# A change to a kernel

A Trainium2 kernel in raw Bass. Each change is traced through the code before it is run; then its result is given, and at the end why.

## The inputs

From the reference program:

~~~python
kernel_name = 'mk_flamingo_gated_d1_seqx_r4_f0c29f'
~~~

The reference program's inputs, by name, type and shape:

~~~text
x: float32 [64, 128, 512]
ctx_2048: float32 [64, 128, 512]
g_xattn: float32 [1]
g_ffn: float32 [1]
L0_xattn_Wh: float32 [4, 128, 128]
L0_xattn_wg_w: float32 [512, 512]
L0_xattn_wo_w: float32 [512, 512]
L0_xattn_gn_gamma: float32 [512]
L0_xattn_gn_beta: float32 [512]
L0_ffn_gate_w: float32 [1408, 512]
L0_ffn_up_w: float32 [1408, 512]
L0_ffn_down_w: float32 [512, 1408]
L0_ffn_gate_s: float32 [1408]
L0_ffn_up_s: float32 [1408]
L0_ffn_down_s: float32 [512]
~~~

## The kernel

This version passes the check below. Parts that the changes do not touch are left out, as marked.

~~~python
import numpy as np
import concourse.bass as bass
from concourse import mybir
from contextlib import ExitStack
B, S, D, H, HD, NI = 64, 128, 512, 4, 128, 11
INTER = NI * 128
NG = B // 4
LATE = B - 4
NS = 8
NP = (NG - NS) // 2
SEMAPHORES = (
# ... lines 12 to 18 stand in the diff
    + ["p1", "p2", "p3", "p4", "p5", "p6", "p7", "p1c", "p5c", "sa", "sb", "oph", "hsh"]
    + ["sand", "opt", "opl", "oplp", "hsl", "u2", "c12", "c21", "c22", "ha", "hb"]
# ... lines 21 to 27 stand in the diff
        self.engine, self.s, self.seen = engine, s, {}
    def wait_ge(self, name, value):
        if self.seen.get(name, 0) < value:
            self.seen[name] = value
            self.engine.wait_ge(self.s[name], value)
def ctl(g, h):
    return 4 * g + h - 1
# ... lines 35 to 41 stand in the diff
    return len(PARTS) * m + n + 1
# ... lines 43 to 48 left out
def gated_layer(nc, x, ctx_t, wh, wh_t, wg, wo, gate_t, up_t, down_t, cols, rows, decay, eye, out):
    f32, f32r, u32, i32 = mybir.dt.float32, mybir.dt.float32r, mybir.dt.uint32, mybir.dt.int32
# ... lines 51 to 53 left out
    stack = ExitStack()
    with stack:
        def sb(name, shape, dt=f32):
            return stack.enter_context(nc.sbuf_tensor(name, shape, dt))
        def f(ap):
            return ap.bitcast(f32)
        at = {}
        def placed(name, shape, dt=f32):
            at[name] = -(-nc.sbuf_base // 32) * 32
            return sb(name, shape, dt)
        def over(name, base, kib, shape, dt=f32):
            return nc.alloc_sbuf_tensor_at(name, shape, dt, offset=at[base] + int(1024 * kib))
# ... lines 66 to 68 left out
        wgs = [xreg[:, 2048 * i:2048 * i + 2048].rearrange("p (k n) -> p k n", k=4) for i in range(2)]
# ... lines 70 to 74 left out
        tbuf = misc[:, 0:1024].rearrange("p (t n) -> p t n", t=2)
        wyt = [placed(f"wyt{i}", [128, 4, 256], f32r) for i in range(2)]
        turned = [placed(f"turned{i}", [128, 4, 256]) for i in range(2)]
        down = xreg[:, 0:NI * 512].rearrange("p (i n) -> p i n", i=NI)
        a_sb = [placed(f"a{i}", [128, 512], f32r) for i in range(2)]
        xbuf = placed("xbuf", [128, 2, 512])
# ... lines 81 to 86 left out
        xnt = [[part(16 * b + 8 * i, 512, k=4) for i in range(2)] for b in range(2)]
# ... lines 88 to 101 left out
        xr = placed("xr", [128, 8, 512])
# ... lines 103 to 110 stand in the diff
        mv = sb("mv", [128, 8, 2])
        rs = sb("rs", [128, 8])
        st2 = sb("st2", [128, 4, 6])
        mv2 = sb("mv2", [128, 8, 2])
# ... lines 115 to 126 stand in the diff
        fb = over("fb", "reg", 60, [128, 2, 4, 256])
        hall = over("hall", "reg", 0, [128, NI, 1024])
        hsp = [[over(f"hsp{b}{part}", "wyt0", 11 * b + 5.5 * part, [128, NI, 128], f32r) for part in range(2)] for b in range(2)]
        wbuf = [over(f"wbuf{i}", *place, [128, 2, 7, 128], f32r) for i, place in enumerate((("reg", 52), ("raw", 0), ("xr", 0)))]
        p1b = [over(f"p1b{i}", "xn", 2 * i, [128, 512]) for i in range(2)]
# ... lines 132 to 138 stand in the diff
        ptb = stack.enter_context(nc.psum_tensor("ptb", [128, 4, 128], f32))
# ... lines 140 to 146 stand in the diff
        wy_s = nc.dram_tensor("wy_scratch", [2, 128, D], f32, kind="Internal").ap()
        x2_s = nc.dram_tensor("x2_scratch", [B // 2, 2, 128, D], f32, kind="Internal").ap()
# ... lines 149 to 170 left out
        def down_bank(t):
            if t < 4 * NS:
                return banks[2 * ((15 * (t // 4) + 11 + t % 4) % 2)]
            return py(t)
# ... lines 175 to 178 left out
        def bank_y(t):
            return of_ps(0, 1) if t in (1, 3) else ptb[:, :, :]
# ... lines 181 to 184 left out
        def pw(t):
            return pyb[:, :] if t < LATE else banks[2 + t % 2]
# ... lines 187 to 192 left out
        def wyt_of(t):
# ... lines 194 to 199 stand in the diff
            return x2t[i][:, :, 256 * (q % 2):256 * (q % 2) + 256]
        s = {name: stack.enter_context(nc.semaphore(f"s_{name}")) for name in SEMAPHORES}
        block = stack.enter_context(nc.Block())
        @block.sync
        def _(e):
# ... lines 205 to 219 left out
            def v_store(t):
                p.wait_ge("vev", t + 1)
# ... lines 222 to 228 stand in the diff
                at = 1408 * (c - 8) + 704 * half
                e.dma_start(stg[:, :], down_flat[:, at:at + 704]).then_inc(s["lowld"], 16)
            def v_load(q):
                if q >= 4:
                    p.wait_ge("vlop", q - 3)
                elif q:
                    p.wait_ge("vlo", q)
                else:
                    p.wait_ge("ctlo", ctl(NG - 1, 3))
# ... lines 238 to 252 stand in the diff
                else:
                    p.wait_ge("xn", 2 * q + 58)
# ... lines 255 to 260 left out
            def residual(q):
# ... lines 262 to 264 left out
                else:
                    p.wait_ge("wolo", 4)
                    p.wait_ge("alo", 1)
                e.dma_start(xr[:, 4 + 2 * (q % 2):6 + 2 * (q % 2), :], x1_s[:, 2 * q:2 * q + 2, :]).then_inc(s[f"res{q % 2}"], 16)
# ... lines 269 to 279 stand in the diff
            def sums_store(u):
                k, half = divmod(u, 2)
# ... lines 282 to 288 stand in the diff
                    e.dma_start(ws_s[:, :, k, o, :].rearrange("j p n -> p j n"),
                                src[row + 128 * k:row + 128 * k + 128, :].rearrange("p (j n) -> p j n", n=128)).then_inc(s["gst"], 16)
            def weights_in(n):
                if n < 3:
                    p.wait_ge("sst", 64)
                    p.wait_ge("gst", 96)
# ... lines 295 to 301 stand in the diff
                    p.wait_ge("x1s1", 16 * (B // 4))
# ... lines 303 to 305 left out
            def pair_in(q):
                p.wait_ge("x2s", 16 * (q - 1))
                if q < 2 * NS + 4:
                    p.wait_ge("wo", B)
                else:
                    p.wait_ge("opl", 5 * ((q - 2 * NS) // 4))
                to = fb if q % 4 < 2 else fa
                blocks_in(x2_s[q], to[:, q % 2, :, :], "x2l")
            def blocks_in(scratch, dst, name):
                src = scratch.rearrange("t (u r) (c a j) -> a r c (t u) j", u=4, c=4, a=4)
# ... lines 316 to 326 stand in the diff
# ... lines 327 to 335 left out
            e.dma_start(xr[:, 7, :].rearrange("p (h n) -> p h n", h=4), wh.rearrange("h d e -> d h e")).then_inc(s["whr2"], 16)
            ct_load(0, 0)
            x_load(2)
# ... lines 339 to 345 stand in the diff
# ... lines 346 to 349 left out
                if g < 12:
                    if g >= 8:
                        p.wait_ge(f"scr{g % 2}", 16 * (g // 2))
                    src, dst, _ = chunks[g]
# ... lines 354 to 401 left out
# ... lines 402 to 411 stand in the diff
# ... lines 412 to 416 left out
            for g in range(NS):
                for step in range(15):
# ... lines 419 to 426 left out
# ... lines 427 to 451 stand in the diff
                            for q in range(4):
                                pair_in(2 * NS + q)
# ... lines 454 to 457 left out
            out_store(2 * NS - 1)
            for m in range(NP):
# ... lines 460 to 468 stand in the diff
                        residual(q)
                        residual(q + 1)
                    if n and j and n + 2 < NI * NP:
# ... lines 472 to 477 stand in the diff
# ... lines 478 to 487 left out
        def _(e):
# ... lines 489 to 515 left out
            def v_hi(q):
# ... lines 517 to 523 left out
                e.copy(vs_of(q)[0], raw[:, 0:2, :]).then_inc(s["vhi"])
            def wo_hi(k):
# ... lines 526 to 545 stand in the diff
                e.copy(x2_pair(q, 0), turned[1][:, :, :]).then_inc(s["tb2h"])
# ... lines 547 to 651 left out
            p.wait_ge("cols", 16)
# ... lines 653 to 663 stand in the diff
            x2_hi(1)
            w_out(LATE + 3)
# ... lines 666 to 676 stand in the diff
                    if step < 11:
                        silu(g, step)
# ... lines 679 to 686 stand in the diff
            for m in range(NP):
# ... lines 688 to 704 left out
        def _(e):
# ... lines 706 to 723 left out
                e.tensor_tensor(xt_to(t, 1), bank_x(t), f(xt_to(t, 0)), ALU.subtract).then_inc(s["tbxe"])
# ... lines 725 to 732 left out
                e.tensor_tensor(wgs[1][:, k, :], tmp[:, k, :], f(wgs[0][:, k, :]), ALU.subtract).then_inc(s["wglo"])
# ... lines 734 to 741 left out
            def low_bits(src, name):
                p.wait_ge("ones", 3)
                for other, count in checks.items():
                    p.wait_ge(other, count)
                width = src.shape[-1]
                e.scalar_tensor_tensor(lowacc[:, 0:width], src.bitcast(u32), 0xFFF, lowacc[:, 0:width],
                                       ALU.bitwise_and, ALU.bitwise_or).then_inc(s[name])
                checks[name] += 1
            def low_weights(c, half):
# ... lines 751 to 753 left out
                else:
                    p.wait_ge("lowld", 16 * (2 * c + half - 15))
                    low_bits(stg[:, :], "and")
# ... lines 757 to 763 stand in the diff
            def wo_lo(k):
# ... lines 765 to 806 stand in the diff
                p.wait_ge("tg", 1)
                e.scalar_tensor_tensor(xr[:, t % 4, :], py(t), tg[:, 0:1], xr[:, t % 4, :], ALU.mult, ALU.add).then_inc(s["x1"])
            def stats2(t):
                p.wait_ge("x1", t + 1)
                e.bn_stats(st2[:, t % 4, :], xr[:, t % 4, :]).then_inc(s["st2"])
                p.wait_ge("st2", t + 1)
                e.bn_aggr(mv2[:, t % 8, :], st2[:, t % 4, :]).then_inc(s["mv2"])
            def norm2(t):
# ... lines 815 to 823 stand in the diff
            def x2_lo(t):
                p.wait_ge("tb2h", t + 1)
                e.tensor_tensor(x2_to(t, 1), bank_y(t), f(x2_to(t, 0)), ALU.subtract).then_inc(s["tb2e"])
            def x2_blocks(t):
                p.wait_ge("xn2", t + 1)
                if t >= 6:
                    p.wait_ge("x2s", 16 * (t // 2 - 2))
                e.transpose(xbuf[:, t % 2, :], xn[:, t % 2, :]).then_inc(s["x2b"])
# ... lines 832 to 920 left out
            def hidden(g, j):
# ... lines 922 to 924 left out
                e.scalar_tensor_tensor(tmp[:, m % 3, :], banks[2 * (n % 2) + 1], colsb[:, NI + j:NI + j + 1], tmp[:, m % 3, :],
                                       ALU.mult, ALU.mult).then_inc(s["h"])
            def finish(t):
# ... lines 928 to 934 stand in the diff
                e.tensor_tensor(xr[:, 4 + t % 4, :], xr[:, 4 + t % 4, :], yb, ALU.add).then_inc(s["of"])
# ... lines 936 to 1020 left out
            e.scalar_tensor_tensor(xr[:, 7, :], xr[:, 7, :], -1.0, xr[:, 7, :], ALU.mult, ALU.max).then_inc(s["ad"])
            p.wait_ge("ad", 2)
            e.tensor_scalar(a_sb[0][:, :], xr[:, 7, :], 1.0, None, ALU.max).then_inc(s["ahi"])
# ... lines 1024 to 1027 left out
            e.tensor_copy(flag[:, :], ptb[0:1, 0, 0:1]).then_inc(s["flag"])
            wo_lo(0)
            wo_lo(1)
# ... lines 1031 to 1052 stand in the diff
            norm2(0)
# ... lines 1054 to 1064 left out
            x2_lo(2)
# ... lines 1066 to 1076 stand in the diff
                        hidden(g, step - 1)
                    if step == 0 and g:
# ... lines 1079 to 1085 stand in the diff
                    if g == NS - 1 and step >= 11:
# ... lines 1087 to 1109 stand in the diff
                            stats2(t + 1)
            for m in range(NP):
# ... lines 1112 to 1122 left out
                    hidden_b(n)
# ... lines 1124 to 1132 stand in the diff
            p = Program(e, s)
            powers = [0]
            def power(dst, var, eps, name):
# ... lines 1136 to 1151 stand in the diff
                    p.wait_ge("v", 4 * g - 4)
# ... lines 1153 to 1156 left out
            def v_pair_lo(q):
                p.wait_ge("vhi", q + 1)
# ... lines 1159 to 1176 stand in the diff
            def p15(n):
# ... lines 1178 to 1192 left out
                e.tensor_tensor(hid[1][:, m % 11, :], tmp[:, m % 3, :], f(hid[0][:, m % 11, :]), ALU.subtract).then_inc(s["hlo"])
# ... lines 1194 to 1227 left out
            y_rstd(3)
            rstd2(0)
# ... lines 1230 to 1252 stand in the diff
            for m in range(NP):
# ... lines 1254 to 1262 left out
        def _(e):
            p = Program(e, s)
            def three(dst, lhs, rhs, k, n):
                for i, (a, b) in enumerate(((0, 0), (0, 1), (1, 0))):
                    last = e.matmul(dst, lhs[a], rhs[b], start=(k == 0 and i == 0), stop=(k == n - 1 and i == 2))
                return last
            def four(bank, src):
                for k in range(4):
                    last = e.transpose(bank[:, k, :], src[:, 128 * k:128 * k + 128], ident[:, :])
                return last
# ... lines 1273 to 1285 left out
            def v(t, half):
# ... lines 1287 to 1295 left out
                for h in (2 * half, 2 * half + 1):
                    for n, (i, q) in enumerate(((0, 0), (1, 0), (0, 1))):
                        last = e.matmul(ps[t % 2][:, h, :, :], ct[g % 2][i][:, h, 128 * b:128 * b + 128],
                                        wh_and_z(q, h, b), start=(n == 0), stop=(n == 2))
# ... lines 1300 to 1308 stand in the diff
                    p.wait_ge("vev", B)
# ... lines 1310 to 1337 stand in the diff
                    p.wait_ge("tbwe", t + 3)
# ... lines 1339 to 1394 left out
            def seven(exact, n):
# ... lines 1396 to 1417 left out
# ... lines 1418 to 1424 stand in the diff
# ... lines 1425 to 1453 left out
            def first_groups(exact):
                for g in range(NS):
                    for step in range(15):
# ... lines 1457 to 1463 stand in the diff
                            up_mm(exact, g, step)
# ... lines 1465 to 1468 left out
            wt = xr[:, 6, :].rearrange("p (h n) -> p h n", h=4)
            for h in range(4):
                last = e.matmul(pz[0][:, 128 * h:128 * h + 128], wt[:, h, :], wt[:, h, :], start=True, stop=True)
# ... lines 1472 to 1517 left out
# ... lines 1518 to 1532 stand in the diff
# ... lines 1533 to 1554 left out
def kernel(x, ctx_2048, g_xattn, g_ffn, L0_xattn_Wh, L0_xattn_wg_w, L0_xattn_wo_w, L0_xattn_gn_gamma, L0_xattn_gn_beta,
# ... lines 1556 to 1560 left out
    def laid(a):
        return _np.ascontiguousarray(a)
    c = {k: _np.asarray(v) for k, v in dict(
        x=x, ctx=ctx_2048, gx=g_xattn, gf=g_ffn, wh=L0_xattn_Wh, wg=L0_xattn_wg_w, wo=L0_xattn_wo_w,
        gamma=L0_xattn_gn_gamma, beta=L0_xattn_gn_beta, gw=L0_ffn_gate_w, uw=L0_ffn_up_w, dw=L0_ffn_down_w,
        gs=L0_ffn_gate_s, us=L0_ffn_up_s, ds=L0_ffn_down_s).items()}
    arrays = {
# ... lines 1568 to 1573 left out
        "in_gate_t": laid(c["gw"].T),
        "in_up_t": laid(c["uw"].T),
# ... lines 1576 to 1583 stand in the diff
    nc = _bacc.Bacc("TRN2", target_bir_lowering=False, num_devices=1, dynamic_dma_scratch_size=256)
    args = [nc.dram_tensor(n, a.shape, _mybir.dt.from_np(a.dtype), kind="ExternalInput").ap() for n, a in arrays.items()]
# ... lines 1586 to 1589 left out
~~~

## The check

Each version is built for the chip and then run in the instruction-level simulator with its race detector on. The run must end, and the outputs must be finite and agree with the reference within bounds. A version can fail by a data race, a semaphore race, a deadlock, NaN or inf, wrong values, a read of memory that it has not written, or a refusal by the build. The simulator fills memory that was never written with NaN and refuses most reads of bytes that still belong to an earlier tile.

## Change 1, to the kernel above

~~~diff
--- before.py
+++ after.py
@@ -12,7 +12,7 @@
     ["xf", "eye", "whr", "whr2", "wgr", "cols", "rows", "dec", "wor", "wor3", "dld", "outb", "lowld", "vld"]
     + [f"xl{i}" for i in range(4)]
     + [f"{name}{i}" for name in ("ct", "vst", "wst", "wl", "xa", "x1s", "res", "out") for i in range(2)]
-    + ["wys0", "wys1", "wyl", "x2s", "x2l"]
+    + ["wys", "wyl", "x2s", "x2l"]
     + ["scr0", "scr1", "wld0", "wld1"]
     + ["ones", "eps", "rs", "rs2", "cthi", "ctlo", "sadd", "p15"]
     + ["wq0", "wq1", "wq2", "sst", "gst"]
@@ -21,7 +21,7 @@
     + ["G", "tbx", "tbw", "tb2", "z", "v", "w", "lows", "o", "wo", "gm", "um", "dn"]
     + ["tbxh", "tbwh", "tb2h", "Ghi", "whhi", "cthf", "zhi", "wghi", "vev", "wev", "vhi", "wohi", "tg", "si", "hhi"]
     + ["st", "mv", "xn", "tbxe", "tbwe", "tb2e", "Glo", "whlo", "ctlf", "zlo", "wglo", "acc", "and", "low", "lowm"]
-    + ["ad", "ahi", "alo", "flag", "vlo", "vlop", "wolo", "y1", "y2", "wy", "wylo", "wyb", "x2b", "x1", "st2", "mv2", "xn2", "ds", "h", "hlo"]
+    + ["ad", "ahi", "alo", "flag", "vlo", "vlop", "wolo", "nm", "nr", "aff", "wm", "wylo", "wyb", "x2b", "x1", "st2", "mv2", "nm2", "xn2", "ds", "h", "hlo"]
     + ["oe", "of"])
 class Program:
     def __init__(self, engine, s):
@@ -35,7 +35,7 @@
 def first_step(q):
     return 7 * (q - 3) // 2 + 1 if q > 2 else -2
 def pieces(n):
-    return [(q, n - first_step(q)) for q in range(2, B // 2) if 0 <= n - first_step(q) <= 12]
+    return [(q, n - first_step(q)) for q in range(2, B // 2) if 0 <= n - first_step(q) <= 11]
 PARTS = [(0, 0, 5), (1, 0, 5), (0, 5, 9), (1, 5, 9), (0, 9, NI), (1, 9, NI)] + [(i, *part) for i in range(2, 8) for part in ((0, 5), (5, NI))]
 def parts_with(m, i, unit):
     n = [k for k, (tile, first, end) in enumerate(PARTS) if tile == i and first <= unit < end][0]
@@ -103,8 +103,9 @@
         xn = placed("xn", [128, 2, 512])
         tmp = sb("tmp", [128, 4, 512])
         raw = placed("raw", [128, 4, 512])
-        colsb = sb("colsb", [128, 2 * NI + 2])
-        rowsb = sb("rowsb", [128, 3, 512])
+        colsb = sb("colsb", [128, 2 * NI + 10])
+        ds = sb("ds", [128, 512])
+        nbuf = placed("nbuf", [128, 2, 512])
         ident = sb("ident", [128, 128])
         tg = sb("tg", [128, 2])
         st = sb("st", [128, 4, 6])
@@ -115,12 +116,13 @@
         rs2 = sb("rs2", [128, 8])
         lowm = sb("lowm", [128, 1])
         ones = sb("ones", [128, 1])
-        nhalf = sb("nhalf", [128, 1])
+        nhalf = sb("nhalf", [128, 2])
+        nm = sb("nm", [128, 8])
+        nm2 = sb("nm2", [128, 8])
         flag = sb("flag", [1, 1], i32)
-        gamma, beta, ds = rowsb[:, 0, :], rowsb[:, 1, :], rowsb[:, 2, :]
         yb = tmp[:, 3, :]
-        sums = over("sums", "wyt0", 0, [128, 6, 4, 128])
-        lowacc = over("lowacc", "wyt0", 12, [128, 768], u32)
+        sums = [over(f"sums{i}", "wyt0", 12 * i, [128, 6, 4, 128]) for i in range(2)]
+        lowacc = over("lowacc", "nbuf", 0, [128, 768], u32)
         units = [("gate", 4 * i) for i in range(11)] + [("reg", 68 + 4 * i) for i in range(3)]
         oper = [[over(f"op{i}{part}", *units[2 * i + part], [128, 2, 512], f32r) for part in range(2)] for i in range(7)]
         fa = over("fa", "reg", 44, [128, 2, 4, 256])
@@ -132,7 +134,7 @@
         p5b = [over(f"p5b{i}", "misc", 2 * i, [128, 512]) for i in range(2)]
         u2b = over("u2b", "reg", 80, [128, 512])
         c12b = over("c12b", "reg", 82, [128, 512])
-        c22b, c21b = gamma, beta
+        c22b, c21b = nbuf[:, 0, :], nbuf[:, 1, :]
         ps = [stack.enter_context(nc.psum_tensor(f"ps{i}", [128, 4, 2, 128], f32)) for i in range(2)]
         banks = [p[:, 2 * i:2 * i + 2, :, :].rearrange("p a b n -> p (a b n)") for p in ps for i in range(2)]
         po = stack.enter_context(nc.psum_tensor("po", [128, 2, 2, 256], f32))
@@ -140,7 +142,7 @@
         pyb = stack.enter_context(nc.psum_tensor("pyb", [128, 512], f32))
         pz = [po[:, i, :, :].rearrange("p a n -> p (a n)") for i in range(2)]
         v_s = nc.dram_tensor("v_scratch", [128, B, D], f32, kind="Internal").ap()
-        w_s = nc.dram_tensor("w_scratch", [128, B, D], f32, kind="Internal").ap()
+        w_s = nc.dram_tensor("w_scratch", [NG, 128, 4, 512], f32, kind="Internal").ap()
         gate_s = nc.dram_tensor("gate_scratch", [D, INTER], f32, kind="Internal").ap()
         up_s = nc.dram_tensor("up_scratch", [D, INTER], f32, kind="Internal").ap()
         down_s = nc.dram_tensor("down_scratch", [INTER, D], f32, kind="Internal").ap()
@@ -194,6 +196,10 @@
             if t in (1, 3):
                 return wyt_first
             return [w[:, :, 128 * (t % 2):128 * (t % 2) + 128] for w in wyt]
+        def wt_of(q):
+            return xbuf[:, :, :].rearrange("p t (k n) -> p (t k) n", n=256) if q == 1 else raw[:, 2:4, :].rearrange("p t (k n) -> p (t k) n", n=256)
+        def tile_of(pair, t):
+            return pair[:, :, 128 * (t % 2):128 * (t % 2) + 128]
         def wo_from(k):
             return xr[:, 4 + k, :] if k < 3 else stg[:, 0:512]
         def x2_pair(q, i):
@@ -222,7 +228,7 @@
                 e.dma_start(v_s[:, t, :], tmp[:, 2 + t % 2, :]).then_inc(s[f"vst{t % 2}"], 16)
             def w_store(t):
                 p.wait_ge("wev", t + 1)
-                e.dma_start(w_s[:, t, :], tmp[:, t % 2, :]).then_inc(s[f"wst{t % 2}"], 16)
+                e.dma_start(w_s[t // 4, :, t % 4, :], tmp[:, t % 2, :]).then_inc(s[f"wst{t % 2}"], 16)
             def low_load(c, half):
                 n = 2 * c + half
                 p.wait_ge("and", n)
@@ -238,15 +244,19 @@
                 p.wait_ge("vst0", 16 * (q + 1))
                 p.wait_ge("vst1", 16 * (q + 1))
                 e.dma_start(raw[:, 0:2, :], v_s[:, 2 * q:2 * q + 2, :]).then_inc(s["vld"], 16)
-            def w_load(t):
-                if t >= 6:
-                    p.wait_ge("wyb", t - 5)
-                elif t >= 2:
-                    p.wait_ge("tbw", t - 1)
-                else:
+            def w_load(q):
+                if q == 0:
                     p.wait_ge("ctlo", ctl(NG - 1, 3))
-                p.wait_ge(f"wst{t % 2}", 16 * (t // 2 + 1))
-                e.dma_start(raw[:, 2 + t % 2, :], w_s[:, t, :]).then_inc(s[f"wl{t % 2}"], 16)
+                elif q == 1:
+                    p.wait_ge("sst", 64)
+                    p.wait_ge("sand", 16)
+                elif q == 2:
+                    p.wait_ge("tbwe", 2)
+                else:
+                    p.wait_ge("wylo", q - 2)
+                p.wait_ge("wst0", 32 * (q // 2 + 1))
+                p.wait_ge("wst1", 32 * (q // 2 + 1))
+                e.dma_start(wt_of(q), w_s[q // 2, :, :, 256 * (q % 2):256 * (q % 2) + 256]).then_inc(s[f"wl{q % 2}"], 16)
             def x_again(q):
                 if q >= 2:
                     p.wait_ge(f"x1s{q % 2}", 16 * (q // 2))
@@ -269,11 +279,9 @@
             def out_store(q):
                 p.wait_ge("of", 2 * q + 2)
                 e.dma_start(out_v[:, 2 * q:2 * q + 2, :], xr[:, 4 + 2 * (q % 2):6 + 2 * (q % 2), :]).then_inc(s[f"out{q % 2}"], 16)
-            def wy_out(t):
-                p.wait_ge("wyb", t - 3)
-                if t >= 6:
-                    p.wait_ge("wyl", 64 * (t // 2 - 2))
-                e.dma_start(wy_s[t % 2], tbuf[:, t % 2, :]).then_inc(s[f"wys{t % 2}"], 16)
+            def y_out(q):
+                p.wait_ge("wyb", 2 * q - 2)
+                e.dma_start(wy_s.rearrange("t p n -> p t n"), tbuf).then_inc(s["wys"], 16)
             def x2_out(q):
                 p.wait_ge("x2b", 2 * q - 2)
                 e.dma_start(x2_s[q].rearrange("t p n -> p t n"), xbuf[:, :, :]).then_inc(s["x2s"], 16)
@@ -282,7 +290,7 @@
                 j0, j1 = ((0, 6), (6, 11))[half]
                 p.wait_ge("sadd", 4 * u + 4)
                 e.dma_start(ws_s[j0:j1, :, k, S1:S4 + 1, :].rearrange("j p o n -> p j (o n)"),
-                            sums[:, 0:j1 - j0, :, :].rearrange("p j o n -> p j (o n)")).then_inc(s["sst"], 16)
+                            sums[u % 2][:, 0:j1 - j0, :, :].rearrange("p j o n -> p j (o n)")).then_inc(s["sst"], 16)
             def weights_copy(o):
                 src, row = {G1: (gate_s, 0), G2: (gate_s, 256), U2: (up_s, 256)}[o]
                 for k in range(2):
@@ -295,7 +303,7 @@
                 if n == 0:
                     p.wait_ge("o", B // 2)
                 if n == 1:
-                    p.wait_ge("wyb", B - 4)
+                    p.wait_ge("wylo", B // 2 - 2)
                     p.wait_ge("vlop", B // 2 - 3)
                 if n == 2:
                     p.wait_ge("x1s0", 16 * (B // 4))
@@ -316,11 +324,9 @@
                 for a in range(4):
                     to = dst[32 * a:32 * a + 32, :, :].rearrange("r c (x j) -> r c x j", j=32)
                     e.dma_start(to, src[a]).then_inc(s[name], 16)
-            def wy_in(q):
-                p.wait_ge("wys0", 16 * (q - 1))
-                p.wait_ge("wys1", 16 * (q - 1))
-                if q > 2:
-                    p.wait_ge("wylo", q - 2)
+            def y_in(q):
+                p.wait_ge("wys", 16 * (q - 1))
+                p.wait_ge(*(("wm", q + 2) if q > 2 else ("wm", 4)))
                 blocks_in(wy_s, turned[0], "wyl")
             def x2_in(q):
                 p.wait_ge("x2s", 16 * (q - 1))
@@ -339,7 +345,7 @@
             e.dma_start(tmp[:, :, :], wg.rearrange("(k p) n -> p k n", p=128)).then_inc(s["wgr"], 16)
             x_load(3)
             e.dma_start(colsb[:, :], cols).then_inc(s["cols"], 16)
-            e.dma_start(rowsb[:, :, :], rows).then_inc(s["rows"], 16)
+            e.dma_start(ds[:, :], rows).then_inc(s["rows"], 16)
             for g in range(NG):
                 more = g + 1 < NG
                 if g in (7, 9, 11, 13):
@@ -402,10 +408,6 @@
             w_store(LATE)
             w_store(LATE + 1)
             w_store(LATE + 2)
-            w_load(2)
-            w_load(3)
-            w_load(4)
-            w_load(5)
             w_store(LATE + 3)
             v_load(3)
             p.wait_ge("scr0", 96)
@@ -427,25 +429,21 @@
                     if g == 0 and 5 <= step < 8:
                         weights_copy((G1, G2, U2)[step - 5])
                     for q, piece in pieces(15 * g + step):
-                        if piece == 12:
+                        if piece == 11:
                             x2_out(q)
                             x1_store(q)
                         if piece == 3:
-                            wy_out(2 * q)
-                            if q + 1 < B // 2:
-                                w_load(2 * q + 2)
+                            y_out(q)
+                            y_in(q)
                         if piece == 2 and q + 2 < B // 2:
                             v_load(q + 2)
                         if piece == 4:
-                            wy_out(2 * q + 1)
-                            if q + 1 < B // 2:
-                                w_load(2 * q + 3)
-                            wy_in(q)
-                        if piece == 6:
+                            w_load(q)
+                        if piece == 5:
                             x_again(q)
-                    if g + 1 < NS and step == (9 if g else 11):
+                    if g + 1 < NS and step == (9 if g else 10):
                         x2_in(2 * g + 2)
-                    if g + 1 < NS and step == (12 if g else 14):
+                    if g + 1 < NS and step == (12 if g else 13):
                         x2_in(2 * g + 3)
                     if g == NS - 1:
                         if step == 5:
@@ -460,9 +458,6 @@
                 q = 2 * NS + 4 * m
                 for j in range(NI):
                     n = NI * m + j
-                    if j == 3 and m + 1 < NP:
-                        for i in range(4):
-                            pair_in(q + 4 + i)
                     if j == 2 and m:
                         out_store(q - 1)
                     if j == 6:
@@ -472,6 +467,8 @@
                         weights_in(n + 2)
                     if j == NI - 1 and m + 1 < NP:
                         weights_in(n + 3)
+                    if j in (2, 4, 6, 8) and m + 1 < NP:
+                        pair_in(q + 3 + j // 2)
                 out_store(q)
                 residual(q + 2)
                 out_store(q + 1)
@@ -526,20 +523,52 @@
                 p.wait_ge("wor" if k < 3 else "wor3", 16)
                 p.wait_ge("v", B - 4)
                 e.copy(wos[0][k], wo_from(k)).then_inc(s["wohi"])
+            def y_normal(t):
+                p.wait_ge("o", t // 2 + 1)
+                p.wait_ge("nm", t + 1 if t < 4 else t // 2 + 3)
+                if t >= 6:
+                    p.wait_ge("wyb", t - 5)
+                elif t >= 2:
+                    p.wait_ge("tbw", t - 1)
+                e.activation(nbuf[:, t % 2, :].rearrange("p (a n) -> p a n", a=2), po[:, :, t % 2, :], ACT.Identity,
+                             bias=nm[:, t % 8:t % 8 + 1], scale=rs[:, t % 8:t % 8 + 1]).then_inc(s["nr"])
+            def affine(dst, src):
+                for k in range(4):
+                    last = e.activation(dst[:, k, :], src[:, k, :], ACT.Identity, bias=colsb[:, 2 * NI + 6 + k:2 * NI + 7 + k],
+                                        scale=colsb[:, 2 * NI + 2 + k:2 * NI + 3 + k])
+                last.then_inc(s["aff"])
+            def y_affine(t):
+                p.wait_ge("cols", 16)
+                p.wait_ge("tbw", t + 1)
+                if t >= 2:
+                    p.wait_ge("wm", t - 1)
+                affine(tile_of(turned[0], t), bank_y(t))
+            def y_pair_affine(q):
+                p.wait_ge("wyl", 64 * (q - 1))
+                affine(turned[0], turned[0])
             def wy_hi(t):
-                p.wait_ge("tbw", t + 1)
+                p.wait_ge("wm", t + 1)
                 if t == 1:
                     p.wait_ge("w", LATE)
                 elif t:
                     p.wait_ge("wo", {2: 1, 3: 2}.get(t, t))
-                e.copy(wyt_of(t)[0][:, :, :], bank_y(t)).then_inc(s["tbwh"])
+                e.copy(wyt_of(t)[0][:, :, :], tile_of(wt_of(t // 2), t)).then_inc(s["tbwh"])
+            def norm2_pair(q):
+                for t in (2 * q, 2 * q + 1):
+                    p.wait_ge("nm2", q - 1)
+                    if t >= 6:
+                        p.wait_ge("x2b", t - 5)
+                    else:
+                        p.wait_ge("tb2", t - 1)
+                    e.activation(xn[:, t % 2, :], xr[:, t % 4, :], ACT.Identity, bias=nm2[:, t % 8:t % 8 + 1],
+                                 scale=rs2[:, t % 8:t % 8 + 1]).then_inc(s["xn2"])
             def x2_hi(t):
                 p.wait_ge("tb2", t + 1)
                 e.copy(x2_to(t, 0), bank_y(t)).then_inc(s["tb2h"])
             def wy_pair_hi(q):
-                p.wait_ge("wyl", 64 * (q - 1))
+                p.wait_ge("wm", q + 3)
                 p.wait_ge("wo", 2 * q if q > 2 else 3)
-                e.copy(wyt[0][:, :, :], turned[0][:, :, :]).then_inc(s["tbwh"])
+                e.copy(wyt[0][:, :, :], wt_of(q)).then_inc(s["tbwh"])
             def x2_pair_hi(q):
                 p.wait_ge("x2l", 64 * (q - 1))
                 p.wait_ge("um", 11 * (q // 2))
@@ -653,11 +682,19 @@
             e.activation(tg[:, :], colsb[:, 2 * NI:2 * NI + 2], ACT.Tanh).then_inc(s["tg"])
             v_hi(1)
             w_out(LATE)
+            y_normal(0)
+            y_normal(1)
             w_out(LATE + 1)
             w_out(LATE + 2)
+            y_affine(0)
+            y_affine(1)
             wy_hi(0)
+            y_normal(2)
             wy_hi(1)
+            y_normal(3)
+            y_affine(2)
             wy_hi(2)
+            y_affine(3)
             wy_hi(3)
             v_hi(2)
             x2_hi(0)
@@ -666,11 +703,13 @@
             x2_hi(2)
             x2_hi(3)
             v_hi(3)
+            y_normal(4)
+            y_normal(5)
             for g in range(NS):
                 for step in range(15):
                     if 1 <= step <= 11:
                         hidden_hi(11 * g + step - 1)
-                    if g + 1 < NS and step == (11 if g else 12):
+                    if g + 1 < NS and step == 11:
                         x2_pair_hi(2 * g + 2)
                     if g + 1 < NS and step == (13 if g else 14):
                         x2_pair_hi(2 * g + 3)
@@ -679,8 +718,15 @@
                     for q, piece in pieces(15 * g + step):
                         if piece == 0 and q + 1 < B // 2:
                             v_hi(q + 1)
+                        if piece == 1:
+                            y_normal(2 * q)
+                            y_normal(2 * q + 1)
+                        if piece == 5:
+                            y_pair_affine(q)
                         if piece == 6:
                             wy_pair_hi(q)
+                        if piece == 9:
+                            norm2_pair(q)
                     if g == NS - 1 and step >= 11:
                         for k in ((0, 1, 2), (3,), (4, 5), (6,))[step - 11]:
                             operand_hi(0, k)
@@ -757,7 +803,7 @@
             def low_sums(u, quarter):
                 p.wait_ge("sadd", 4 * u + 4)
                 n = (768, 640)[u % 2]
-                low_bits(sums[:, :, :, :].rearrange("p j o n -> p (j o n)")[:, n * quarter:n * quarter + n], "sand")
+                low_bits(sums[u % 2][:, :, :, :].rearrange("p j o n -> p (j o n)")[:, n * quarter:n * quarter + n], "sand")
             def v_lo(q):
                 p.wait_ge("vhi", q + 1)
                 e.tensor_tensor(vs_of(q)[1], raw[:, 0:2, :], f(vs_of(q)[0]), ALU.subtract).then_inc(s["vlo"])
@@ -765,42 +811,33 @@
                 p.wait_ge("wohi", k + 1)
                 p.wait_ge("v", B)
                 e.tensor_tensor(wos[1][k], wo_from(k), f(wos[0][k]), ALU.subtract).then_inc(s["wolo"])
-            def halves(ap):
-                return ap.rearrange("p (a n) -> p a n", a=2)
             def y_stats(t):
                 p.wait_ge("o", t // 2 + 1)
                 e.bn_stats(st[:, t % 4, :], po[:, :, t % 2, :]).then_inc(s["st"])
                 p.wait_ge("st", B + t + 1)
                 e.bn_aggr(mv[:, t % 8, :], st[:, t % 4, :]).then_inc(s["mv"])
             yb_read = [("vst1", 16 * (B // 2))]
-            def y_to(t):
-                return yb if t < 4 else tbuf[:, t % 2, :]
-            def y_scaled(t):
-                p.wait_ge("mv", B + t + 1)
-                p.wait_ge("rows", 16)
-                if t < 4:
-                    p.wait_ge(*yb_read[0])
-                    yb_read[0] = ("wy", t + 1)
-                elif t < 6:
+            def y_blocks(t):
+                p.wait_ge("nr", t + 1)
+                if t >= 6:
+                    p.wait_ge("wys", 16 * (t // 2 - 2))
+                else:
                     p.wait_ge("alo", 1)
                     p.wait_ge("wolo", 4)
-                else:
-                    p.wait_ge(f"wys{t % 2}", 16 * (t // 2 - 2))
-                e.scalar_tensor_tensor(halves(y_to(t)), po[:, :, t % 2, :], mv[:, t % 8, 0:1], halves(gamma), ALU.subtract,
-                                       ALU.mult).then_inc(s["y1"])
-            def y_second(t):
-                p.wait_ge("y1", t + 1)
-                p.wait_ge("rs", B + t + 1)
-                e.scalar_tensor_tensor(y_to(t), y_to(t), rs[:, t % 8:t % 8 + 1], beta, ALU.mult, ALU.add).then_inc(s["y2"])
-                p.wait_ge("y2", t + 1)
-                p.wait_ge(f"wl{t % 2}", 16 * (t // 2 + 1))
-                e.tensor_tensor(raw[:, 2 + t % 2, :], raw[:, 2 + t % 2, :], y_to(t), ALU.mult).then_inc(s["wy"])
+                e.transpose(tbuf[:, t % 2, :], nbuf[:, t % 2, :]).then_inc(s["wyb"])
+            def wy_mul(t):
+                p.wait_ge("aff", t + 1)
+                p.wait_ge(f"wl{t // 2 % 2}", 16)
+                wt = tile_of(wt_of(t // 2), t)
+                e.tensor_tensor(wt, wt, tile_of(turned[0], t), ALU.mult).then_inc(s["wm"])
+            def wy_pair_mul(q):
+                p.wait_ge("aff", q + 3)
+                p.wait_ge(f"wl{q % 2}", 16 * (q // 2 + 1))
+                e.tensor_tensor(wt_of(q), wt_of(q), turned[0][:, :, :], ALU.mult).then_inc(s["wm"])
             def wy_lo(t):
                 p.wait_ge("tbwh", t + 1)
-                e.tensor_tensor(wyt_of(t)[1][:, :, :], bank_y(t), f(wyt_of(t)[0][:, :, :]), ALU.subtract).then_inc(s["tbwe"])
-            def wy_blocks(t):
-                p.wait_ge("wy", t + 1)
-                e.transpose(tbuf[:, t % 2, :], raw[:, 2 + t % 2, :]).then_inc(s["wyb"])
+                e.tensor_tensor(wyt_of(t)[1][:, :, :], tile_of(wt_of(t // 2), t), f(wyt_of(t)[0][:, :, :]),
+                                ALU.subtract).then_inc(s["tbwe"])
             def x1(t):
                 p.wait_ge("wo", t + 1)
                 p.wait_ge(f"xa{t // 2 % 2}", 16 * (t // 4 + 1))
@@ -815,9 +852,7 @@
                 p.wait_ge("rs2", t + 1)
                 p.wait_ge("mv2", t + 1)
                 p.wait_ge("x1", t + 1)
-                if t >= 6:
-                    p.wait_ge("x2b", t - 5)
-                elif t >= 2:
+                if t >= 2:
                     p.wait_ge("tb2", t - 1)
                 e.tensor_scalar(xn[:, t % 2, :], xr[:, t % 4, :], mv2[:, t % 8, 0:1], rs2[:, t % 8:t % 8 + 1],
                                 ALU.subtract, ALU.mult).then_inc(s["xn2"])
@@ -928,7 +963,7 @@
                 p.wait_ge("dn", t + 1)
                 p.wait_ge("ds", 1)
                 p.wait_ge(*yb_read[0])
-                e.tensor_tensor(yb, down_bank(t), ds, ALU.mult).then_inc(s["oe"])
+                e.tensor_tensor(yb, down_bank(t), ds[:, :], ALU.mult).then_inc(s["oe"])
                 yb_read[0] = ("of", t + 1)
                 p.wait_ge("oe", t + 1)
                 p.wait_ge(f"res{t // 2 % 2}", 16 * (t // 4 + 1))
@@ -1031,22 +1066,18 @@
             v_lo(1)
             y_stats(0)
             y_stats(1)
-            y_scaled(0)
-            y_second(0)
-            y_scaled(1)
             wo_lo(2)
             wo_lo(3)
-            y_second(1)
+            wy_mul(0)
+            wy_mul(1)
             wy_lo(0)
             y_stats(2)
             y_stats(3)
-            y_scaled(2)
             wy_lo(1)
-            y_second(2)
+            wy_mul(2)
             x1(0)
-            y_scaled(3)
             wy_lo(2)
-            y_second(3)
+            wy_mul(3)
             stats2(0)
             x1(1)
             wy_lo(3)
@@ -1066,11 +1097,9 @@
             x2_lo(3)
             p.wait_ge("rows", 16)
             p.wait_ge("tg", 1)
-            e.tensor_scalar(ds, ds, tg[:, 1:2], None, ALU.mult).then_inc(s["ds"])
+            e.tensor_scalar(ds[:, :], ds[:, :], tg[:, 1:2], None, ALU.mult).then_inc(s["ds"])
             y_stats(4)
-            y_scaled(4)
             y_stats(5)
-            y_scaled(5)
             for g in range(NS):
                 for step in range(15):
                     if 1 <= step <= 11:
@@ -1079,7 +1108,7 @@
                         finish(4 * g - 1)
                     if step >= 12:
                         finish(4 * g + step - 12)
-                    if g + 1 < NS and step == (11 if g else 12):
+                    if g + 1 < NS and step == 11:
                         x2_pair_lo(2 * g + 2)
                     if g + 1 < NS and step == (13 if g else 14):
                         x2_pair_lo(2 * g + 3)
@@ -1087,23 +1116,20 @@
                         prepare(0, step - 11)
                     for q, piece in pieces(15 * g + step):
                         t = 2 * q
-                        if piece == 11:
+                        if piece == 10:
+                            x2_blocks(t)
                             x2_blocks(t + 1)
-                        if piece == 10:
-                            norm2(t)
-                            norm2(t + 1)
-                            x2_blocks(t)
-                        if piece in (2, 3):
-                            y_second(t + piece - 2)
-                            wy_blocks(t + piece - 2)
+                        if piece == 6:
+                            wy_pair_mul(q)
+                        if piece == 2:
+                            y_blocks(t)
+                            y_blocks(t + 1)
+                        if piece == 0:
+                            y_stats(t)
+                            y_stats(t + 1)
                     for q, piece in pieces(15 * g + step):
                         t = 2 * q
-                        if piece in (0, 1):
-                            y_stats(t + piece)
-                            y_scaled(t + piece)
-                    for q, piece in pieces(15 * g + step):
-                        t = 2 * q
-                        if piece == 9:
+                        if piece == 8:
                             x1(t)
                             stats2(t)
                             x1(t + 1)
@@ -1124,9 +1150,9 @@
                 c21(n)
                 hidden_a(n)
                 for i in range(7):
+                    finish(t + i)
                     if m + 1 < NP:
                         prepare_beside(m + 1, i)
-                    finish(t + i)
             finish(B - 1)
         @block.gpsimd
         def _(e):
@@ -1136,16 +1162,35 @@
                 e.tensor_scalar(dst, var, eps, None, ALU.add).then_inc(s["eps"])
                 powers[0] += 1
                 p.wait_ge("eps", powers[0])
-                e.tensor_tensor(dst, dst, nhalf[:, :], ALU.pow).then_inc(s[name])
+                e.tensor_tensor(dst, dst, nhalf[:, 0:dst.shape[-1]], ALU.pow).then_inc(s[name])
+            def minus_mean(dst, mean, std, name):
+                e.tensor_tensor(dst, mean, std, ALU.mult).then_inc(s["eps"])
+                powers[0] += 1
+                p.wait_ge("eps", powers[0])
+                e.tensor_scalar(dst, dst, -1.0, None, ALU.mult).then_inc(s[name])
             def rstd(t):
                 p.wait_ge("mv", t + 1)
                 power(rs[:, t % 8:t % 8 + 1], mv[:, t % 8, 1:2], 1e-5, "rs")
             def y_rstd(t):
                 p.wait_ge("mv", B + t + 1)
                 power(rs[:, t % 8:t % 8 + 1], mv[:, t % 8, 1:2], 1e-3, "rs")
+                p.wait_ge("rs", B + t + 1)
+                minus_mean(nm[:, t % 8:t % 8 + 1], mv[:, t % 8, 0:1], rs[:, t % 8:t % 8 + 1], "nm")
+            def y_rstd_pair(q):
+                i = 2 * q % 8
+                p.wait_ge("mv", B + 2 * q + 2)
+                power(rs[:, i:i + 2], mv[:, i:i + 2, 1], 1e-3, "rs")
+                p.wait_ge("rs", B + q + 3)
+                minus_mean(nm[:, i:i + 2], mv[:, i:i + 2, 0], rs[:, i:i + 2], "nm")
             def rstd2(t):
                 p.wait_ge("mv2", t + 1)
                 power(rs2[:, t % 8:t % 8 + 1], mv2[:, t % 8, 1:2], 1e-5, "rs2")
+            def rstd2_pair(q):
+                i = 2 * q % 8
+                p.wait_ge("mv2", 2 * q + 2)
+                power(rs2[:, i:i + 2], mv2[:, i:i + 2, 1], 1e-5, "rs2")
+                p.wait_ge("rs2", q + 3)
+                minus_mean(nm2[:, i:i + 2], mv2[:, i:i + 2, 0], rs2[:, i:i + 2], "nm2")
             def ct_split(g, h):
                 p.wait_ge(f"ct{h // 2}", 16 * (g + 1))
                 if g >= 2:
@@ -1159,18 +1204,19 @@
                 e.tensor_tensor(vs_of(q)[1], raw[:, 0:2, :], f(vs_of(q)[0]), ALU.subtract).then_inc(s["vlop"])
             def wy_pair_lo(q):
                 p.wait_ge("tbwh", q + 3)
-                e.tensor_tensor(wyt[1][:, :, :], turned[0][:, :, :], f(wyt[0][:, :, :]), ALU.subtract).then_inc(s["wylo"])
+                e.tensor_tensor(wyt[1][:, :, :], wt_of(q), f(wyt[0][:, :, :]), ALU.subtract).then_inc(s["wylo"])
             def weight_sums(n):
                 u, o = divmod(n, 4)
                 k, half = divmod(u, 2)
                 cols = (slice(0, 768), slice(768, INTER))[half]
                 g1, g2, u1, u2 = [f(w[:, i, cols]).rearrange("p (j n) -> p j n", n=128)
                                   for w, i in ((gate, k), (gate, 2 + k), (up, k), (up, 2 + k))]
-                to = [sums[:, 0:(6, 5)[half], o, :] for o in range(4)]
+                to = [sums[u % 2][:, 0:(6, 5)[half], o, :] for o in range(4)]
                 p.wait_ge("wld0", 32 * (k + 1))
                 p.wait_ge("wld1", 32 * (k + 1))
-                p.wait_ge("sst", 16 * u)
-                p.wait_ge("sand", 4 * u)
+                if u >= 2:
+                    p.wait_ge("sst", 16 * (u - 1))
+                    p.wait_ge("sand", 4 * (u - 1))
                 p.wait_ge("sadd", n)
                 x, y, op = ((u1, u2, ALU.add), (to[0], g1, ALU.subtract), (g1, u1, ALU.subtract), (g2, to[1], ALU.subtract))[o]
                 e.tensor_tensor(to[o], x, y, op).then_inc(s["sadd"])
@@ -1230,23 +1276,21 @@
             rstd2(1)
             rstd2(2)
             rstd2(3)
-            y_rstd(4)
-            y_rstd(5)
+            y_rstd_pair(2)
             v_pair_lo(3)
             for g in range(NS):
                 for step in range(15):
                     if 1 <= step <= 11:
                         hidden_lo(11 * g + step - 1)
                     for q, piece in pieces(15 * g + step):
-                        if piece in (0, 1):
-                            y_rstd(2 * q + piece)
+                        if piece == 0:
+                            y_rstd_pair(q)
                         if piece == 1 and q + 1 < B // 2:
                             v_pair_lo(q + 1)
                         if piece == 7:
                             wy_pair_lo(q)
-                        if piece == 9:
-                            rstd2(2 * q)
-                            rstd2(2 * q + 1)
+                        if piece == 8:
+                            rstd2_pair(q)
                     if g == NS - 1 and step == 11:
                         operand_lo(0, 1)
                         operand_lo(0, 2)
@@ -1300,9 +1344,8 @@
                 if half:
                     last.then_inc(s["v"])
             def w(t):
-                p.wait_ge("tbxe", t + 1)
+                p.wait_ge("tbxe", 4 * (t // 4) + 4)
                 if t:
-                    p.wait_ge("wglo", 4)
                     p.wait_ge("wev", t - (1 if t >= LATE else 0))
                 if t >= LATE:
                     p.wait_ge("acc", B)
@@ -1310,28 +1353,28 @@
                 for k in range(4):
                     if t == 0:
                         p.wait_ge("wglo", k + 1)
-                    last = three(pw(t), [q[:, k, 128 * (t % 4):128 * (t % 4) + 128] for q in xnt[t // 4 % 2]],
-                                 [q[:, k, :] for q in wgs], k, 4)
+                    last = three(pw(t), [q[:, k, 128 * (t % 4):128 * (t % 4) + 128] for q in wgs],
+                                 [q[:, k, :] for q in xnt[t // 4 % 2]], k, 4)
                 last.then_inc(s["w"])
             def o(q):
                 p.wait_ge(*(("vlo", q + 1) if q < 3 else ("vlop", q - 2)))
                 p.wait_ge("alo", 1)
                 if q:
-                    p.wait_ge("y1", 2 * q)
+                    p.wait_ge("nr", 2 * q)
                 for h in range(4):
                     last = three(po[:, h // 2, :, 128 * (h % 2):128 * (h % 2) + 128], [a[:, h, :] for a in a_parts],
                                  [b[:, :, 128 * h:128 * h + 128] for b in vs_of(q)], 0, 1)
                 last.then_inc(s["o"])
-            def wy_t(t):
-                p.wait_ge("wy", t + 1)
+            def y_t(t):
+                p.wait_ge("nr", t + 1)
                 if t == 0:
                     p.wait_ge("tbxe", B)
                 if t == 1:
                     p.wait_ge("vev", B)
                     p.wait_ge("acc", B)
                 if t in (2, 3):
-                    p.wait_ge("tbwe", t - 1)
-                four(bank_y(t), raw[:, 2 + t % 2, :]).then_inc(s["tbw"])
+                    p.wait_ge("aff", t - 1)
+                four(bank_y(t), nbuf[:, t % 2, :]).then_inc(s["tbw"])
             def x2_t(t):
                 p.wait_ge("xn2", t + 1)
                 if t < 2:
@@ -1418,7 +1461,7 @@
                 if n >= 2:
                     p.wait_ge("c21", n - 1)
                 else:
-                    p.wait_ge("y1", B)
+                    p.wait_ge("nr", B)
                 if j == 0:
                     p.wait_ge("opl", 5 * m + 3)
                 add(p6, S2, T2, 0, 2).then_inc(s["p6"])
@@ -1457,7 +1500,7 @@
                         for q, piece in pieces(15 * g + step):
                             if piece == 0:
                                 o(q)
-                            if piece == 9:
+                            if piece == 8:
                                 wo_mm(2 * q, range(4))
                                 wo_mm(2 * q + 1, range(4))
                         if step < 11:
@@ -1518,15 +1561,15 @@
             o(0)
             w(LATE + 1)
             w(LATE + 2)
-            wy_t(0)
+            y_t(0)
             o(1)
-            wy_t(1)
+            y_t(1)
             wo_mm(0, range(4))
             wo_mm(1, (0, 1))
-            wy_t(2)
+            y_t(2)
             wo_mm(1, (2, 3))
             wo_mm(2, (0, 1))
-            wy_t(3)
+            y_t(3)
             wo_mm(2, (2, 3))
             wo_mm(3, (0, 1))
             x2_t(0)
@@ -1576,8 +1619,9 @@
         "in_down_t": laid(c["dw"].T),
         "in_cols": laid(_np.concatenate([c["gs"].reshape(NI, 128).T, c["us"].reshape(NI, 128).T,
                                          _np.broadcast_to(c["gx"][0:1], (128, 1)),
-                                         _np.broadcast_to(c["gf"][0:1], (128, 1))], axis=1)),
-        "in_rows": laid(_np.broadcast_to(_np.stack([c["gamma"], c["beta"], c["ds"]]), (128, 3, D))),
+                                         _np.broadcast_to(c["gf"][0:1], (128, 1)),
+                                         c["gamma"].reshape(4, 128).T, c["beta"].reshape(4, 128).T], axis=1)),
+        "in_rows": laid(_np.broadcast_to(c["ds"], (128, D))),
         "in_decay": decay_t(),
         "in_eye": _np.eye(128, dtype=_np.float32),
     }
~~~

### Trace

1. Hunks in order.
 - Semaphores: wys0/wys1 become `wys`; y1, y2 and wy become nm, nr, aff, wm and nm2. `pieces` now runs 0 to 11.
 - SBUF: colsb has 2*NI+10 columns, rowsb shrinks to `ds`, and nbuf, nm, nm2 and a two-wide nhalf appear. `sums` becomes two overlays at wyt0+0 and wyt0+12 KiB. lowacc moves onto nbuf, and c22b/c21b move there too.
 - DRAM: w_s becomes [NG,128,4,512]. New helpers are wt_of and tile_of.
 - Sync: w_store, w_load by pairs, y_out/y_in, sums_store with `sums[u % 2]`, weights_in(1), pair_in at j 2, 4, 6, 8, and new piece numbers.
 - ScalarE: y_normal, affine, norm2_pair, new tail order.
 - VectorE: y_blocks, wy_mul, wy_pair_mul, new tail and pieces; finish before prepare_beside.
 - GpSimd: minus_mean, pair rstd, double-buffered weight_sums with changed sst/sand waits.
 - TensorE: w with swapped operands, o, y_t, later waits on nr. Host: gamma and beta join cols.

2. Does w keep its meaning? `three(pw(t), [q[:, k, 128 * (t % 4)...] for q in wgs], [q[:, k, :] for q in xnt...])` gives a 128-feature chunk against 512 tokens. `w_s[t // 4, :, t % 4, :]` stores chunk t%4 of group t//4, and w_load takes 256 tokens of it. gamma and beta as `reshape(4,128).T` at columns 24 to 27 and 28 to 31 match feature 128k+p, and colsb has 32 columns. The layout agrees. Dropping wglo for t>0 is harmless, since w(0) waits up to 4 on the same engine. Whether xnt is overwritten before all four w of a group finish depends on lines left out.

3. Counts of the normalisation chain. rs gets B+4 from y_rstd(0..3), then one per pair, so pair q=2 makes B+5 = `B + q + 3`. nm is 4 after the singles and 5 after q=2, equal to t//2+3 for t=4. aff and wm reach 5 after q=2, which is q+3. At q=31 nm, aff and wm are 34 and rs is B + 34. `y_in` asks wm q+2, the multiply of pair q-1, before overwriting turned[0]. For q=2 it asks 4. All agree.

4. Can sync block the chain in the piece loop? For q=2, first_step is -2, so pieces 2 and later run from step 0: y_blocks at 0, y_out and y_in at 1, w_load(2) at 2, affine at 3, mul and hi at 4, lo at 5. For q=3 (first step 1) `y_in(3)` at step 4 waits wm 5, from the step 4 mul, whose inputs were queued at steps 1 and 2. w_load(3) at step 5 waits wylo 1, from gpsimd step 5, which needs nothing later on sync. The last q=31 starts at 99 and ends at 110 of 120 steps. No cycle is printed.

5. norm2_pair: rs2 is 4 plus one per pair (`q + 3`), nm2 is q-1. `x2b` counts from t=4, so t=6 waiting for 1 is right. xn and xbuf reuse agree with these.

6. w_load semaphores: pair q waits wst0 and wst1 at 32*(q//2+1). Each group makes two stores of each parity, 32 in all, and the last pair asks 512 of 512. raw is reused after `tbwe` 2 or `wylo` q-2; xbuf serves q=1 only, before x2_blocks(4). This closes.

7. `wys` carries one DMA per pair: y_out(q) waits wyb 2q-2, and the next y_blocks waits `16 * (t // 2 - 2)`. At most one y_out is pending where its value is read, so the merge is clean.

8. Does nbuf collide with lowacc? y_normal(0) needs nm 1, which needs y_stats(0), placed on VectorE after the flag copy. lowacc is VectorE's scratch and its visible users are earlier there. Its remaining reduction stands in lines left out.

9. PSUM: y_normal(0) on ScalarE waits only nm 1, while y_stats(1) on VectorE may still read the other half of the same `po` banks; for pairs nm follows both statistics. The Trainium skill's PSUM page says two engines in one bank and quadrant collide, two reads included. This is a hardware hazard for t=0/1 and 2/3. It is two reads, so whether the check counts it is uncertain.

10. Now sst. Sync: `p.wait_ge("sadd", 4 * u + 4)`, then the DMA with `.then_inc(s["sst"], 16)`. The former GpSimd wait was `p.wait_ge("sst", 16 * u)` before the first sum of u, so only one store could be pending at that read. The new wait is `if u >= 2: p.wait_ge("sst", 16 * (u - 1))`.
 - u=0: sums[0], store 0 once sadd is 4.
 - u=1: sums[1], no sst wait, sadd reaches 8, store 1 may issue.
 - u=2: overwrites sums[0], waits sst 16. On the printed lines stores 0 and 1 may both be in flight, each adding 16.
 - u=3: overwrites sums[1], waits sst 32. sadd is 12, so on the printed lines store 2 may be in flight as well as store 1.

11. Does anything make the 16 of u=2 belong to store 0? The sand wait, 4, follows VectorE reads of sums[0]. No printed line on sync waits for sst between the stores; its sst waits are at 64. The DMA page states that completion is not first-in first-out on one issuing engine, and that two DMAs in flight on one semaphore can meet a wait before the earlier one has landed. So on the printed lines store 1's increments can meet the wait meant for store 0, and GpSimd then overwrites sums[0] while store 0 reads it. The kernel elsewhere splits such streams by parity (wst0/1, res0/1, wl0/1), and sst has no such split. This does not close.

12. Aliasing of sums[1]. wyt 8 KiB, turned 8 KiB and a_sb 4 KiB put xbuf at 20 to 24, so sums[1] covers turned[1], a_sb and xbuf. w_load(1) waits sst 64 and sand 16 for xbuf. The a_sb[0] write shows only an `ad` wait; an earlier sst wait may lie in lines left out. This stays open, behind step 11.

13. Remaining places: pair_in at j=2 to 8 keeps its opl wait; finish before prepare_beside only reorders VectorE. `nhalf[:, 0:dst.shape[-1]]` matches one or two columns. The filling of nhalf is left out.

14. Weighing: the sst wait comes in the first phase, ahead of the po overlap and the a_sb question, and on the printed lines can be met by either of two unordered stores. The forecast is a semaphore race, with a bank conflict or data race next. A pass remains possible if omitted sync waits separate the stores.

Verdict before the run: it fails with a semaphore race (chance of passing: 30 in 100).

### Result

The version failed with a data race.

~~~text
PsumBankConflict: PSUM bank conflict (core 0): Activation READ(po) and the earlier DVE READ(po) both use PSUM bank 4, partitions 0-31, and nothing orders them: the earlier instruction is DVE instruction #445 and engine Activation is only synchronized with DVE instructions through #444.
Prior Instruction I-5150 : DVE BNStats out=[dt.float32@st_set+6:[[24, 128], [1, 6]]] in=[dt.float32@po_set+256:[[1024, 128], [512, 2], [1, 256]]]  update:S[s_st]++1
Current Instruction I-2249 : ACT Activation wait:S[s_nm]>=1 out=[dt.float32@nbuf_set:[[1024, 128], [1, 512]]] in=[dt.float32@po_set:[[1024, 128], [512, 2], [1, 256]], dt.float32@nm_set:[[8, 128], [1, 1]], dt.float32@rs_set:[[8, 128], [1, 1]], 0] func=ActivationFunctionType.Identity  update:S[s_nr]++1
~~~

## Trying a fix

Step 9 found it: `y_normal(0)` reads bank 4 at `nm` 1, beside `y_stats(1)`, DVE #445; tiles 2/3 match. Both statistics must precede either read. Another dropped order is mended: `y_out(q)` rewrites `wy_s` without waiting for `y_in(q - 1)` through `wyl`.

~~~diff
--- before.py
+++ after.py
@@ -282,4 +282,6 @@
             def y_out(q):
                 p.wait_ge("wyb", 2 * q - 2)
+                if q > 2:
+                    p.wait_ge("wyl", 64 * (q - 2))
                 e.dma_start(wy_s.rearrange("t p n -> p t n"), tbuf).then_inc(s["wys"], 16)
             def x2_out(q):
@@ -526,4 +528,6 @@
             def y_normal(t):
                 p.wait_ge("o", t // 2 + 1)
+                if t < 4:
+                    p.wait_ge("st", B + 2 * (t // 2) + 2)
                 p.wait_ge("nm", t + 1 if t < 4 else t // 2 + 3)
                 if t >= 6:
~~~

`st` reaches B + 2 and B + 4 after both reads of each early pair, and the next statistics wait through `o` for `nr`, so counts and order close without a cycle. The `wyl` count 64 * (q - 2) belongs to loads already issued. Remaining risk is the shared `sst` of step 11 and later reuse of memory in left-out lines; a pass is somewhat likelier than not. Chance of passing: 57 in 100.

The patched version passed the check.

The patched version passed, without a run on a chip. The `st` wait cures the bank conflict; the `wyl` wait closes an order found by reading, which no run tested alone. "Both statistics must precede either read" is too strong: a `y_stats(1)` that waits for `nr` 1 would order the pair as well. Given up are the overlap of `y_normal(0)` and `y_normal(2)` with the second statistics, and that of `y_out(q)` with `y_in(q - 1)`. Whether the `sst` wait needs mending stays open, as the lines that call `sums_store` are left out.

## Why change 1 failed

The deciding rule is in the message and in the Trainium skill's PSUM page: two engines may not touch one bank and quadrant unordered, reads included. Before the change `y_scaled` read po on VectorE, the statistics' own engine, so no second engine read these banks beside them.

For `wy_s` the rule is that a store over bytes that a load reads has to be ordered after those reads. Within one ring a later write comes after an earlier read, but nothing orders the packets across engines, so a wait for the load's completion is what orders the two here. `wy_out` carried that wait on `wyl`.

On a chip, overlapping reads raise `PSUM_COLLISION` and mostly return wrong data, by that page. Whether the GpSimd chain delays ScalarE enough to avoid overlap is not run.

The trace in hindsight. Step 9 held the real cause but doubted it: "It is two reads, so whether the check counts it is uncertain". The page cited says read against read collides, and the result counts this PSUM bank conflict as a data race, so step 14 should have ranked it first.

Steps 10 and 11 made the forecast on `sst`. The patched version leaves those lines alone and passes, so the check does not object and the forecast of a semaphore race was false. The calls of `sums_store` and the waits around them are left out, so the printed lines do not show whether something orders the two stores; if nothing does, the hazard of two DMAs on one semaphore stays on a chip.

Step 7 was false: "the merge is clean". It counted `wys` only and missed the removed `wyl` wait in `wy_out`. Pair 3 has `y_normal(6)` at step 2, while `y_pair_affine(2)`, the wait on `wyl` 64, comes at step 3. So `y_out(3)` may overwrite `wy_s` under the reads of `y_in(2)`; likely a second race, but no run showed it. The patched version adds `p.wait_ge("wyl", 64 * (q - 2))` there.

To carry over. When a read of a PSUM tile moves to another engine, check that it is ordered, before or after, against every access the old engine makes to the same banks, the neighbouring half-tile and plain reads included. When stores are merged, list each wait the old store carried.
